# A change to a kernel

A Trainium2 kernel in raw Bass. Each change is traced through the code before it is run; then its result is given, and at the end why.

## The inputs

From the reference program:

~~~python
kernel_name = 'mk_xattn_ffn_d1_seqx_r8_581a45'
~~~

The reference program's inputs, by name, type and shape:

~~~text
x: float32 [16, 128, 256]
ctx_2048: float32 [16, 128, 256]
L0_xattn_theta_w: float32 [64, 128]
L0_xattn_theta_b: float32 [64]
L0_xattn_phi_w: float32 [64, 128]
L0_xattn_phi_b: float32 [64]
L0_xattn_g_w: float32 [64, 128]
L0_xattn_g_b: float32 [64]
L0_xattn_ln_gamma: float32 [64, 256]
L0_xattn_ln_beta: float32 [64, 256]
L0_xattn_out_w: float32 [128, 64]
L0_xattn_out_b: float32 [128]
L0_ffn_Wg: float32 [16, 256]
L0_ffn_W1: float32 [16, 176, 256]
L0_ffn_W3: float32 [16, 176, 256]
L0_ffn_W2: float32 [16, 256, 176]
L0_ffn_Ws1: float32 [352, 256]
L0_ffn_Ws3: float32 [352, 256]
L0_ffn_Ws2: float32 [256, 352]
~~~

## The kernel

This version passes the check below. Parts that the changes do not touch are left out, as marked.

~~~python
from contextlib import ExitStack
import numpy as np
import concourse.bass as bass
from concourse import mybir
ALU = mybir.AluOpType
ACT = mybir.ActivationFunctionType
AX = mybir.AxisListType
F32 = mybir.dt.float32
F16 = mybir.dt.float16
I32 = mybir.dt.int32
U32 = mybir.dt.uint32
P = 128
B = 16
T = 256
L = 64
NE = 16
NU = NE + 2
NF = 176
FC = NF // 2
NG = 4
TOPG = 2
TOPK = 4
EPS = 1e-5
# ... lines 24 to 45 stand in the diff
        def sem(name):
            return stack.enter_context(nc.semaphore(name))
        def span(at, n):
            return slice(at, at + n) if isinstance(at, int) else bass.ds(at, n)
        def wait(eng, s, n):
            if not isinstance(n, int) or n > 0:
                eng.wait_ge(s, n)
        def own_wait(eng):
            eng.nop(nofuse=True)
        par = sb("par", [P, NCOLS])
        hal = sb("hal", [P, 3 * P], F16)
        ident16, tri16, ones16 = hal[:, 0:P], hal[:, P:2 * P], hal[:, 2 * P:3 * P]
        def c(name, rows=P):
            a, b = COLS[name]
# ... lines 60 to 69 stand in the diff
        st1 = sb("st1", [P, B, 6])
        mv1 = sb("mv1", [P, B, 2])
        r1 = sb("r1", [P, B])
        xn = sb("xn", [P, 2, T])
        th = sb("th", [L, 2, T])
        ph = sb("ph", [L, 2, T])
        g_sb = sb("g_sb", [P, 2, 2 * L])
# ... lines 77 to 95 left out
        xn2 = sb("xn2", [P, 2, T])
        Q = 4
# ... lines 98 to 103 left out
        score = sb("score", [P, Q * NE])
# ... lines 105 to 108 left out
        gsel = sb("gsel", [P, Q * NG])
        gsub = sb("gsub", [P, Q * NG])
        masked = sb("masked", [P, Q * NE])
        top8 = sb("top8", [P, Q * 8])
        repl = sb("repl", [P, Q * NE])
        sel = sb("sel", [P, Q * NE])
# ... lines 115 to 130 stand in the diff
        nt_i = sb("nt_i", [P, NE], I32)
        nt_s = sb("nt_s", [P, NE], I32)
        nt_f = sb("nt_f", [P, NE])
        ntc = sb("ntc", [P, NE])
        te = sb("te", [1, NT])
        tst0 = sb("tst0", [1, NT])
# ... lines 137 to 142 stand in the diff
        hh = sb("hh", [P, 2, 2 * NF], F16)
# ... lines 144 to 154 stand in the diff
        par_in, ctx_in_s, wst_in0, wst_in1 = sem("par_in"), sem("ctx_loaded"), sem("wst_in0"), sem("wst_in1")
        x_in = [sem(f"x_in{i}") for i in range(4)]
        wst_in = [wst_in0, wst_in1]
        names = ("stat_done aggr_done r1_eps r1_done wg_hi wg_lo base_set xn_ready xc_ready tp_mm thph_ready g_mm g_ready s_mm max_ready "
                 "p_ready pt_mm pt_ready rs_ready t_mm tx_ready ts_done ta_done tmv_ready st_mm gmv_done vneg_ready "
# ... lines 160 to 173 stand in the diff
        def pipeline(eng, step):
            for s in range(FIRST):
                step(s, s)
            with eng.Fori(FIRST, LAST - 3, 4) as i:
                for v in range(4):
                    step(i + v, v)
            for s in range(LAST, STEPS):
                step(s, s % 4)
        def does(s, lag):
# ... lines 183 to 196 stand in the diff
            for u in range(2):
                step(0, u)
            with eng.Fori(1, B) as b:
                for u in range(2):
                    step(b, u)
# ... lines 202 to 205 left out
        U, H, Y = [TP, GP], [SP_, PT], [TS, HO]
        X16 = [b.bitcast(F16)[:, 0:4 * P] for b in (XB, LB)]
        H16 = [h.bitcast(F16)[0:FC, 0:4 * P] for h in H]
        block = stack.enter_context(nc.Block())
        @block.sync
        def _(sp):
# ... lines 212 to 217 left out
            for n in range(4):
                sp.dma_start(x3[:, 4 * n:4 * n + 4, :], xv[:, 4 * n:4 * n + 4, :]).then_inc(x_in[n], 16)
            sp.dma_start(c3, cv).then_inc(ctx_in_s, 16)
            def load_weights(e, j):
                wait(sp, S["wl_ready"], e - 1)
                sp.dma_start(wst13[:, j, :], w13_in[span(e, 1), :, :].rearrange("a p f -> (a p) f")).then_inc(wst_in[j], 16)
                sp.dma_start(wst2[:, j, :], w2_in[span(e, 1), :, :].rearrange("a p f -> (a p) f")).then_inc(wst_in[j], 16)
            for e in range(2):
                load_weights(e, e)
            with sp.Fori(2, NU - 1, 2) as e:
# ... lines 228 to 254 stand in the diff
            act.wait_ge(par_in, 32)
# ... lines 256 to 263 stand in the diff
                A(th[:, j, :], TP[0:L, 0:T], ACT.Identity, bias=c("thb", L))
                A(ph[:, j, :], TP[0:L, T:2 * T], ACT.Identity, bias=c("phb", L)).then_inc(S["thph_ready"], 1)
            def exps(b, j):
                act.wait_ge(S["max_ready"], b + 1)
                wait(act, S["pt_mm"], b - 1)
                wait(act, S["rs_ready"], b - 1)
# ... lines 270 to 273 left out
            def copy_pT(b, j):
                act.wait_ge(S["pt_mm"], b + 1)
                wait(act, S["t_mm"], b - 1)
                A(pT[:, j, :], PT, ACT.Copy).then_inc(S["pt_ready"], 1)
            def relu(b, j):
                act.wait_ge(S["ht_mm"], b + 1)
                wait(act, S["o_mm"], b - 1)
# ... lines 281 to 287 stand in the diff
                if does(s, 2):
                    high(s - 2, v % 2)
                if does(s, 0):
                    exps(s, v % 2)
                if does(s, 1):
                    relu(s - 1, (v + 1) % 2)
                if does(s, 0):
                    copy_pT(s, v % 2)
                weights_high(s, v)
                if routes(s, v):
                    act.wait_ge(S["route_z"], s - 1)
                    A(qe[:, :], qz[:, :], ACT.Exp).then_inc(S["route_e"], 4)
# ... lines 300 to 306 stand in the diff
                wait(act, G["ht_mm"], n - 1)
                A(hh[:, j, 0:NF], hid[:, j, :], ACT.Copy).then_inc(G["hhi_ready"], 1)
            def sstep(b, u):
                n = 2 * b + u
                if shared(n, 0):
# ... lines 312 to 326 stand in the diff
        @block.tensor
        def _(pe):
            mm, tr = nc.tensor.matmul, nc.tensor.transpose
            ident = c("ident")
            pe.wait_ge(par_in, 32)
            pe.wait_ge(ctx_in_s, 16)
            def project(b, j):
                wait(pe, S["thph_ready"], b)
                mm(TP[0:L, 0:T], c("thw"), ctx_all[:, span(b * T, T)], start=True, stop=True)
                pe.wait_ge(S["xn_ready"], b + 1)
                mm(TP[0:L, T:2 * T], c("phw"), xn[:, j, :], start=True, stop=True).then_inc(S["tp_mm"], 1)
                wait(pe, S["g_ready"], b)
# ... lines 339 to 363 left out
            def mean_all(b, j):
                pe.wait_ge(S["tmv_ready"], b + 1)
                mm(TS[:, 2 * L:2 * L + 2], c("mean"), tmv[:, j, :], start=True, stop=True).then_inc(S["st_mm"], 1)
            def transpose_h(b, j):
                pe.wait_ge(S["hpre_ready"], b + 1)
                wait(pe, S["xr_ready"], b)
                own_wait(pe)
                for h in range(2):
                    i = tr(HO[0:L, h * P:(h + 1) * P], hpre[:, j, h * L:(h + 1) * L], ident)
                i.then_inc(S["ht_mm"], 1)
            def project_out(b, j):
                pe.wait_ge(S["hr_ready"], b + 1)
                mm(HO[:, T:2 * T], c("outw", L), hr[:, j, :], start=True, stop=True).then_inc(S["o_mm"], 1)
            def transpose_rows(b):
# ... lines 378 to 384 stand in the diff
                wait(pe, S["lg_ready"], b)
                if u == 0 and (not isinstance(b, int) or b > 0):
                    pe.wait_ge(S["pre_read"], b)
                for k in range(4):
                    for w in range(2):
                        i = mm(LB[:, u * NE:(u + 1) * NE], xT_all[:, span((b * 4 + k) * P, P)],
# ... lines 391 to 402 left out
            def step(s, v):
                j, k = v % 2, (v + 1) % 2
                if does(s, 0):
                    project(s, j)
                if does(s, 1):
                    attend(s - 1, k)
                if does(s, 2):
                    transpose_rows(s - 2)
                if does(s, 0):
                    scores(s, j)
                if does(s, 1):
                    mean_all(s - 1, k)
                if does(s, 2):
                    if not isinstance(s, int) or s == 2:
                        pe.wait_ge(S["wg_lo"], 1)
                    router(s - 2, (v + 2) % 4)
                if does(s, 1):
                    transpose_h(s - 1, k)
                if does(s, 0):
                    transpose_p(s, j)
                if does(s, 1):
                    project_out(s - 1, k)
# ... lines 425 to 453 stand in the diff
            def sstep(b, u):
# ... lines 455 to 493 stand in the diff
                    dve.wait_ge(x_in[b // 4], 16)
                V.bn_stats(st1[:, b, :], x_all[:, b * T:(b + 1) * T]).then_inc(S["stat_done"], 1)
            for b in range(B):
# ... lines 497 to 503 stand in the diff
            V.scalar_tensor_tensor(wg16[:, :, NE:2 * NE], c("wg").rearrange("p (k e) -> p k e", e=NE), WS,
                                   wg16[:, :, 0:NE], ALU.mult, ALU.subtract).then_inc(S["wg_lo"], 1)
            dve.wait_ge(S["r1_done"], 1)
            def normalise(b, j):
                wait(dve, S["g_mm"], b - 1)
                V.tensor_scalar(xn[:, j, :], x_all[:, span(b * T, T)], mv1[:, span(b, 1), 0:1].rearrange("p a c -> p (a c)"),
                                r1[:, span(b, 1)], ALU.subtract, ALU.mult).then_inc(S["xn_ready"], 1)
            def values(b, j):
                dve.wait_ge(S["g_mm"], b + 1)
                wait(dve, S["t_mm"], b - 1)
                V.tensor_tensor(g_sb[:, j, :], GP[:, 0:2 * L], c("gb"), ALU.add).then_inc(S["g_ready"], 1)
            def row_max(b, j):
                dve.wait_ge(S["s_mm"], b + 1)
                wait(dve, S["p_ready"], b - 1)
# ... lines 518 to 540 left out
                V.scalar_tensor_tensor(hc[:, j, :], tx[:, j, :], gmv[:, j, 0:1], c("gamma"), ALU.subtract, ALU.mult).then_inc(S["hc_done"], 1)
# ... lines 542 to 545 left out
                V.scalar_tensor_tensor(hpre[:, j, :], hc[:, j, :], trs[:, j:j + 1], c("beta"), ALU.mult, ALU.add).then_inc(S["hpre_ready"], 1)
            def residual(b, j):
                dve.wait_ge(S["o_mm"], b + 1)
                dve.wait_ge(S["xc_ready"], b + 1)
                xs = x_all[:, span(b * T, T)]
                V.scalar_tensor_tensor(xs, HO[:, T:2 * T], c("outb"), xs, ALU.add, ALU.add).then_inc(S["xr_ready"], 1)
            def stats2(b, j):
                dve.wait_ge(S["xr_ready"], b + 1)
                own_wait(dve)
                V.bn_stats(st2[:, j, :], x_all[:, span(b * T, T)]).then_inc(S["st2_done"], 1)
                dve.wait_ge(S["st2_done"], b + 1)
                wait(dve, S["r2_ready"], b - 1)
                own_wait(dve)
                V.bn_aggr(mv2[:, j, :], st2[:, j, :]).then_inc(S["mv2_ready"], 1)
            def normalise2(b, j):
                dve.wait_ge(S["r2_ready"], b + 1)
                wait(dve, S["hi_ready"], b - 1)
                V.tensor_scalar(xn2[:, j, :], x_all[:, span(b * T, T)], mv2[:, j, 0:1], r2[:, j:j + 1],
# ... lines 564 to 570 stand in the diff
                V.tensor_copy(xT_all[:, span(b * 4 * P, 4 * P)], XB16).then_inc(S["xt_ready"], 1)
            def logits(b, u):
                dve.wait_ge(S["l_mm"], b + 1)
                V.tensor_scalar(lg[:, u * NE:(u + 1) * NE], LB[:, u * NE:(u + 1) * NE], 1 / WS, None, ALU.mult).then_inc(S["lg_ready"], 1)
# ... lines 575 to 584 stand in the diff
                def after(n):
                    dve.wait_ge(S["route_v"], r0 + n)
                def bc(a, n):
                    return a.unsqueeze(2).broadcast_to([P, a.shape[1], n])
                lg3, z3, e3, sc3, m3 = (rows3(a, NE) for a in (lg, qz, qe, score, masked))
                dve.wait_ge(S["lg_ready"], s - 1)
                V.tensor_reduce(qm[:, :], lg3, AX.X, ALU.max).then_inc(S["route_v"], 1)
                after(1)
                V.tensor_tensor(z3, lg3, bc(qm[:, :], NE), ALU.subtract).then_inc(S["route_z"], 4)
                dve.wait_ge(S["route_e"], s - 1)
                V.tensor_reduce(qs[:, :], e3, AX.X, ALU.add).then_inc(S["route_v"], 1)
                after(2)
                V.reciprocal(qr[:, :], qs[:, :]).then_inc(S["route_v"], 1)
                after(3)
                V.tensor_tensor(sc3, e3, bc(qr[:, :], NE), ALU.mult).then_inc(S["route_v"], 1)
                after(4)
                V.tensor_reduce(gmax[:, :], rows3(score, NG), AX.X, ALU.max).then_inc(S["route_v"], 1)
# ... lines 602 to 608 left out
                V.tensor_tensor(e4, other, own, ALU.is_equal).then_inc(S["route_v"], 1)
# ... lines 610 to 613 left out
                V.tensor_tensor(gcmp[:, :], gcmp[:, :], geq[:, :], ALU.add).then_inc(S["route_v"], 1)
                after(8)
                V.tensor_reduce(grank[:, :], gcmp[:, :].rearrange("p (g h) -> p g h", h=NG), AX.X, ALU.add).then_inc(S["route_v"], 1)
                after(9)
                V.tensor_scalar(gsel[:, :], grank[:, :], float(TOPG), None, ALU.is_lt)
                V.tensor_scalar(gsub[:, :], grank[:, :], float(TOPG), -1.0, ALU.is_lt, ALU.add).then_inc(S["route_v"], 1)
                after(10)
                mg, sg = rows3(masked, NG), rows3(score, NG)
                V.tensor_tensor(mg, sg, bc(gsel[:, :], NG), ALU.mult).then_inc(S["route_v"], 1)
                after(11)
                V.tensor_tensor(mg, mg, bc(gsub[:, :], NG), ALU.add).then_inc(S["route_v"], 1)
# ... lines 625 to 637 left out
                V.tensor_tensor(sel[:, :], masked[:, :], repl[:, :], ALU.subtract).then_inc(S["route_v"], 1)
                after(16)
                V.tensor_scalar(sel16[:, :], sel[:, :], 2.0, None, ALU.is_ge).then_inc(S["sel_ready"], 4)
                V.tensor_scalar(sel[:, :], sel[:, :], 2.0, None, ALU.is_ge).then_inc(S["route_v"], 1)
                after(17)
                V.tensor_tensor_scan(cum[:, :], c("carry"), sel[:, :], 0.0, ALU.mult, ALU.add).then_inc(S["route_v"], 1)
                after(18)
                V.tensor_tensor(cum[:, :], cum[:, :], sel[:, :], ALU.mult).then_inc(S["route_v"], 1)
                after(19)
                k4 = onek[:, :].rearrange("p (q k e) -> p q k e", q=Q, k=TOPK)
                v4 = onev[:, :].rearrange("p (q k e) -> p q k e", q=Q, k=TOPK)
                by_k = lambda a: rows3(a, NE).unsqueeze(2).broadcast_to([P, Q, TOPK, NE])
# ... lines 650 to 659 stand in the diff
                after(23)
                V.tensor_tensor(base[:, :], base[:, :], LB[:, 128:128 + NE], ALU.add).then_inc(S["pre_read"], 4)
                V.tensor_tensor(v4, k4, by_k(slot), ALU.mult).then_inc(S["route_v"], 1)
                after(24)
                V.tensor_reduce(slot_f[:, span(col, Q * TOPK)], onev[:, :].rearrange("p (q e) -> p q e", e=NE), AX.X, ALU.add).then_inc(S["route_v"], 4)
                after(RV)
                V.tensor_copy(slot_k[:, span(col, Q * TOPK)], slot_f[:, span(col, Q * TOPK)]).then_inc(S["slot_ready"], 4)
            def step(s, v):
                j, k = v % 2, (v + 1) % 2
                if does(s, 0):
                    normalise(s, j)
                if does(s, 2):
                    normalise2(s - 2, j)
                if does(s, 1):
                    latent(s - 1, k)
                if does(s, 0):
                    values(s, j)
                if does(s, 2):
                    low(s - 2, j)
                if does(s, 0):
                    row_max(s, j)
                if does(s, 1):
                    latent_norm(s - 1, k)
                if does(s, 2):
                    copy_xT(s - 2)
                if does(s, 1):
                    latent_out(s - 1, k)
                weights_low(s, v)
                if does(s, 2):
                    logits(s - 2, (v + 2) % 4)
                if does(s, 1):
                    residual(s - 1, k)
                    stats2(s - 1, k)
                if routes(s, v):
                    route(s)
            pipeline(dve, step)
            tv = [0]
            def link(i):
                tv[0] += 1
                i.then_inc(S["table_v"], 1)
                dve.wait_ge(S["table_v"], tv[0])
            dve.wait_ge(S["pre_read"], B)
            link(V.tensor_tensor(cnt[:, :], base[:, :], c("base"), ALU.subtract))
            V.tensor_copy(cnt_i[:, :], cnt[:, :]).then_inc(S["counts_ready"], 1)
# ... lines 704 to 711 left out
            ends = ntc[0:1, :].unsqueeze(1).broadcast_to([1, NT, NE])
            link(V.tensor_tensor(i3, ends, c("tau", 1).unsqueeze(2).broadcast_to([1, NT, NE]), ALU.is_le))
            link(V.tensor_reduce(te[:, :], i3, AX.X, ALU.add))
            link(V.tensor_tensor(c3, i3, ends, ALU.mult))
# ... lines 716 to 785 stand in the diff
            pool.wait_ge(par_in, 32)
            pool.wait_ge(S["aggr_done"], B)
            G.tensor_scalar(r1[:, :], mv1[:, :, 1:2].rearrange("p b c -> p (b c)"), EPS, None, ALU.add).then_inc(S["r1_eps"], 1)
            pool.wait_ge(S["r1_eps"], 1)
            G.tensor_tensor(r1[:, :], r1[:, :], c("half"), ALU.pow).then_inc(S["r1_done"], 1)
            pool.wait_ge(ctx_in_s, 16)
            half = c("half")[:, 0:1]
            for s in range(STEPS + 1):
                if does(s, 0):
                    b = s
                    pool.wait_ge(S["xn_ready"], b + 1)
                    xs = x_all[:, b * T:(b + 1) * T]
                    G.tensor_tensor(xs, xs, ctx_all[:, b * T:(b + 1) * T], ALU.add).then_inc(S["xc_ready"], 1)
                if does(s, 1):
# ... lines 800 to 802 left out
                    wait(pool, S["hpre_ready"], b - 1)
                    G.tensor_scalar(vpos[:, j:j + 1], vneg[:, j:j + 1], -1.0, EPS, ALU.mult, ALU.add).then_inc(S["v_done"], 1)
                    pool.wait_ge(S["v_done"], b + 1)
                    G.tensor_tensor(trs[:, j:j + 1], vpos[:, j:j + 1], half, ALU.pow).then_inc(S["trs_ready"], 1)
                    pool.wait_ge(S["mv2_ready"], b + 1)
                    wait(pool, S["xn2_ready"], b - 1)
                    G.tensor_scalar(v2[:, j:j + 1], mv2[:, j, 1:2], EPS, None, ALU.add).then_inc(S["v2_done"], 1)
                    pool.wait_ge(S["v2_done"], b + 1)
                    G.tensor_tensor(r2[:, j:j + 1], v2[:, j:j + 1], half, ALU.pow).then_inc(S["r2_ready"], 1)
                if s >= 6:
                    b = s - 6
                    if b % 4 == 0:
# ... lines 815 to 842 stand in the diff
    g = np.arange(NG)
    return {
        "ident": np.eye(P, dtype=np.float32),
        "mean": np.full((P, P), 1.0 / P, np.float32),
        "lower": tile(g[None, :] < g[:, None]),
# ... lines 848 to 853 stand in the diff
def kernel(x, ctx_2048, L0_xattn_theta_w, L0_xattn_theta_b, L0_xattn_phi_w, L0_xattn_phi_b, L0_xattn_g_w,
           L0_xattn_g_b, L0_xattn_ln_gamma, L0_xattn_ln_beta, L0_xattn_out_w, L0_xattn_out_b, L0_ffn_Wg,
           L0_ffn_W1, L0_ffn_W3, L0_ffn_W2, L0_ffn_Ws1, L0_ffn_Ws3, L0_ffn_Ws2):
    import concourse.bacc as bacc
    from concourse.bass_utils import run_bass_kernel_spmd
    f = lambda a: np.asarray(a)
# ... lines 860 to 865 left out
    consts.update({
        "gamma": latent(L0_xattn_ln_gamma), "beta": latent(L0_xattn_ln_beta),
        "gb": np.broadcast_to(np.tile(f(L0_xattn_g_b), 2), (P, 2 * L)),
# ... lines 869 to 877 left out
    w2 = np.concatenate([f(L0_ffn_W2), f(L0_ffn_Ws2).reshape(T, 2, NF).transpose(1, 0, 2)])
    w13 = np.concatenate([w1, w3], 1).transpose(0, 2, 1).reshape(NU, 2, P, UP1).transpose(0, 2, 1, 3).reshape(NU, P, 2 * UP1)
    w2 = w2.transpose(0, 2, 1).reshape(NU, 2, FC, T).transpose(0, 2, 1, 3).reshape(NU, FC, 2 * T)
# ... lines 881 to 889 left out
~~~

## The check

Each version is built for the chip and then run in the instruction-level simulator with its race detector on. The run must end, and the outputs must be finite and agree with the reference within bounds. A version can fail by a data race, a semaphore race, a deadlock, NaN or inf, wrong values, a read of memory that it has not written, or a refusal by the build. The simulator fills memory that was never written with NaN and refuses most reads of bytes that still belong to an earlier tile.

## Change 1, to the kernel above

~~~diff
--- before.py
+++ after.py
@@ -24,22 +24,26 @@
 WS = 64.0
 REGION = B * P + P
 NT = (B * P * TOPK + NE * (P - 1)) // P + 1
-NT += NT % 2
+NT += -NT % 4
 SLOTS = NE * REGION
 UP1 = 2 * NF
 W13 = 2 * 2 * UP1
 W2 = 2 * 2 * T
+WU = W13 + W2
+ROW32 = T + NE + 1
+ROW = 2 * ROW32
+TOKENS = B * P
 COLS = {}
 _at = 0
 for _n, _w in (("ident", P), ("mean", P), ("lower", NG * NG), ("rank", TOPK * NE), ("carry", 4 * NE),
-               ("base", NE), ("tau", NT), ("half", NE), ("gamma", 2 * L), ("beta", 2 * L), ("gb", 2 * L),
+               ("base", NE), ("token", B), ("pad", 1), ("tau", NT), ("half", NE), ("gamma", 2 * L), ("beta", 2 * L), ("gb", 2 * L),
                ("thw", L), ("phw", L), ("gw", L), ("wg", 2 * NE), ("outw", P), ("outb", 1), ("thb", 1), ("phb", 1)):
     COLS[_n] = (_at, _at + _w)
     _at += _w
 NCOLS = _at
 def build(nc, x, ctx_in, params, halves, w13_in, w2_in, out):
-    scatter_rows = nc.dram_tensor("slot_rows", (SLOTS, 2 * T), F16, kind="Internal").ap()
-    slot_y = nc.dram_tensor("slot_y", (NT * P, T), F32, kind="Internal").ap()
+    scatter_rows = nc.dram_tensor("slot_rows", (SLOTS + P, ROW), F16, kind="Internal").ap()
+    sums = [nc.dram_tensor(f"sums{j}", (TOKENS + P, T), F32, kind="Internal").ap() for j in range(2)]
     with ExitStack() as stack:
         def sb(name, shape, dt=F32):
             return stack.enter_context(nc.sbuf_tensor(name, shape, dt))
@@ -60,10 +64,9 @@
             return par[0:rows, a:b]
         x_all = sb("x_all", [P, B * T])
         ctx_all = sb("ctx_all", [P, B * T])
-        rows_all = sb("rows_all", [P, B * 2 * T], F16)
+        rows_all = sb("rows_all", [P, B * ROW], F16)
         xT_all = sb("xT_all", [P, B * 4 * P], F16)
-        w13 = sb("w13", [P, NU * W13], F16)
-        w2 = sb("w2", [FC, NU * W2], F16)
+        w = sb("w", [P, NU * WU], F16)
         wst13 = sb("wst13", [P, 2, 2 * UP1])
         wst2 = sb("wst2", [FC, 2, 2 * T])
         wg16 = sb("wg16", [P, 2, 2 * NE], F16)
@@ -115,16 +118,13 @@
         sel16 = sb("sel16", [P, Q * NE], F16)
         cum = sb("cum", [P, Q * NE])
         base = sb("base", [P, NE])
+        pad_rows = sb("pad_rows", [P, ROW32])
+        zero_sum = sb("zero_sum", [P, T])
         slot = sb("slot", [P, Q * NE])
         onek = sb("onek", [P, Q * TOPK * NE])
         onev = sb("onev", [P, Q * TOPK * NE])
         slot_f = sb("slot_f", [P, B * TOPK])
-        slot_c = sb("slot_c", [P, B * TOPK])
-        yslot_k = sb("yslot_k", [P, B * TOPK], U32)
         slot_k = sb("slot_k", [P, B * TOPK], U32)
-        wt_k = sb("wt_k", [P, B * TOPK])
-        zeros16 = sb("zeros16", [P, 2 * T], F16)
-        shift = sb("shift", [P, NE])
         cnt = sb("cnt", [P, NE])
         cnt_i = sb("cnt_i", [P, NE], I32)
         nt_a = sb("nt_a", [P, NE])
@@ -137,6 +137,7 @@
         trow = sb("trow", [1, NT])
         tval = sb("tval", [1, NT])
         row_i = sb("row_i", [1, NT], I32)
+        exp_e = sb("exp_e", [1, NT], I32)
         exp_i = sb("exp_i", [1, NT], I32)
         silu = sb("silu", [P, 2, NF])
         hid = sb("hid", [P, 2, NF])
@@ -144,11 +145,21 @@
         hT = sb("hT", [FC, 2, 4 * P], F16)
         m = NT * NE
         ind, indc = ctx_all[0:1, 0:m], ctx_all[0:1, m:2 * m]
-        xg = ctx_all[:, 2 * m:2 * m + 2 * T].bitcast(F16).rearrange("p (j c) -> p j c", j=2)
-        xT = ctx_all[:, 2 * m + 2 * T:2 * m + 4 * T].bitcast(F16).rearrange("p (j c) -> p j c", j=2)
-        y_sb = ctx_all[:, 2 * m + 4 * T:2 * m + 6 * T].rearrange("p (j c) -> p j c", j=2)
         RING = 4
-        yg = ctx_all[:, :].rearrange("p (r k t) -> p r k t", r=RING, k=TOPK)
+        META = NE + 1
+        _at = [0]
+        def reuse(n):
+            _at[0] += n
+            assert _at[0] <= B * T
+            return ctx_all[:, _at[0] - n:_at[0]]
+        meta = reuse(NT * META)
+        xg32 = reuse(RING * ROW32)
+        xg = xg32.bitcast(F16).rearrange("p (j c) -> p j c", j=RING)
+        xg32 = xg32.rearrange("p (j c) -> p j c", j=RING)
+        xT = reuse(2 * 2 * P).bitcast(F16).rearrange("p (j c) -> p j c", j=2)
+        y_sb = reuse(2 * T).rearrange("p (j c) -> p j c", j=2)
+        part = xT_all[:, :].bitcast(F32).rearrange("p (j b t) -> p j b t", j=2, t=T)
+        idx = sb("idx", [P, 2], U32)
         bank = [stack.enter_context(nc.psum_tensor(f"bank{i}", [P, 512], F32)) for i in range(8)]
         TP, GP, SP_, PT, TS, HO, XB, LB = [b[:, :] for b in bank]
         XB16 = XB.bitcast(F16)[:, 0:4 * P]
@@ -160,14 +171,20 @@
                  "v_done trs_ready hc_done hpre_ready ht_mm hr_ready o_mm xr_ready st2_done mv2_ready v2_done "
                  "r2_ready xn2_ready hi_ready lo_ready xt_mm xt_ready l_mm lg_ready wh_ready wl_ready "
                  "route_z route_e route_v sel_ready pre_mm pre_read slot_ready scattered zero_set counts_ready "
-                 "table_v yslot_ready table_ready tails_in gathered_all out_written acc_v").split()
+                 "table_v table_ready tails_in gathered_all out_written acc_v sums_zero meta_set idx_set hidden_used").split()
         S = {n: sem(n) for n in names}
-        gath = [sem(f"gathered{i}") for i in range(RING)]
+        part_in = [sem(f"part_in{n}") for n in range(2)]
         acc_done = sem("acc_done")
         FFN = "xt_mm xt_ready up_mm silu_ready h_ready hhi_ready hlo_ready ht_mm hT_ready dn_mm y_ready".split()
         SH = {n: sem(f"sh_{n}") for n in FFN}
         EX = {n: sem(f"ex_{n}") for n in FFN}
-        xg_in = [sem("xg_in0"), sem("xg_in1")]
+        LAG = {"xg_in": 0, "xt_ready": 1, "hlo_ready": 2, "hT_ready": 3}
+        RS = {n: [sem(f"ex_{n}{m}") for m in range(RING)] for n in LAG}
+        def ring_count(name, t, rel=None):
+            if isinstance(t, int):
+                return 16 * (t // RING + 1) + (16 if t % RING >= RING - LAG[name] else 0)
+            m = rel % RING
+            return 4 * (t - m) + 16 + (16 if m >= RING - LAG[name] else 0)
         y_out = [sem("y_out0"), sem("y_out1")]
         FIRST, LAST = 4, 16
         STEPS = B + 2
@@ -183,14 +200,15 @@
             return not isinstance(s, int) or 0 <= s - lag < B
         def routes(s, v):
             return v == 1 and (not isinstance(s, int) or s >= 5)
-        def expert_pipeline(eng, step):
-            for s in range(4):
-                step(s, s % 2)
-            with eng.Fori(4, NT - 1, 2) as i:
-                for v in range(2):
-                    step(i + v, v)
-            for s in range(NT, NT + 3):
-                step(s, s % 2)
+        def expert_pipeline(eng, step, lags=3):
+            for s in range(RING):
+                step(s, s, None)
+            with eng.Fori(RING, NT - RING + 1, RING) as i:
+                r = eng.snap(4 * i + 16)
+                for v in range(RING):
+                    step(i + v, v, r)
+            for s in range(NT, NT + lags):
+                step(s, s % RING, None)
         def has(s, lag):
             return not isinstance(s, int) or 0 <= s - lag < NT
         def shared_pipeline(eng, step):
@@ -228,27 +246,42 @@
                 load_weights(e, 0)
                 load_weights(e + 1, 1)
             sp.wait_ge(S["zero_set"], 1)
+            for j in range(2):
+                sp.dma_start(sums[j].rearrange("(b p) t -> p b t", p=P),
+                             zero_sum[:, :].unsqueeze(1).broadcast_to([P, B + 1, T])).then_inc(S["sums_zero"], 16)
+            sp.dma_start(scatter_rows[SLOTS:SLOTS + P, :], pad_rows[:, :].bitcast(F16)).then_inc(S["tails_in"], 16)
             sp.wait_ge(S["counts_ready"], 1)
             with sp.Fori(0, NE) as e:
-                n = sp.value_load(cnt_i[0:1, span(e, 1)], min_val=0, max_val=B * P)
-                sp.dma_start(scatter_rows[bass.ds(e * REGION + n, P), :], zeros16[:, :]).then_inc(S["tails_in"], 16)
-            sp.wait_ge(S["tails_in"], 16 * NE)
+                n = sp.value_load(cnt_i[0:1, span(e, 1)], min_val=0, max_val=TOKENS)
+                sp.dma_start(scatter_rows[bass.ds(e * REGION + n, P), :], pad_rows[:, :].bitcast(F16)).then_inc(S["tails_in"], 16)
+            sp.wait_ge(S["tails_in"], 16 * (NE + 1))
             sp.wait_ge(S["scattered"], 16 * B * TOPK)
             sp.wait_ge(S["table_ready"], 1)
-            def load_tile(t, j):
-                wait(sp, EX["xt_mm"], t - 1)
-                r = sp.value_load(row_i[0:1, span(t, 1)], min_val=0, max_val=SLOTS - P)
-                sp.dma_start(xg[:, j, :], scatter_rows[bass.ds(r, P), :]).then_inc(xg_in[j], 16)
-            for t in range(2):
+            def load_tile(t, v):
+                if not isinstance(t, int) or t >= RING:
+                    sp.wait_ge(RS["xt_ready"][v], ring_count("xt_ready", t - RING, v))
+                r = sp.value_load(row_i[0:1, span(t, 1)], min_val=0, max_val=SLOTS)
+                sp.dma_start(xg[:, v, :], scatter_rows[bass.ds(r, P), :]).then_inc(RS["xg_in"][v], 16)
+            for t in range(RING):
                 load_tile(t, t)
-            with sp.Fori(2, NT - 1, 2) as t:
-                load_tile(t, 0)
-                load_tile(t + 1, 1)
-            ov = out.rearrange("b p t -> (b p) t")
-            with sp.Fori(0, B) as b:
-                sp.wait_ge(acc_done, b + 1)
-                sp.dma_start(ov[bass.ds(b * P, P), :], x_all[:, span(b * T, T)]).then_inc(S["out_written"], 16)
-            sp.wait_ge(S["out_written"], 16 * B)
+            with sp.Fori(RING, NT - RING + 1, RING) as t:
+                for v in range(RING):
+                    load_tile(t + v, v)
+            for j in range(2):
+                sp.wait_ge(y_out[j], 8 * NT)
+            sv = [a[0:TOKENS, :].rearrange("(b p) t -> p b t", p=P) for a in sums]
+            ov = out.rearrange("b p t -> p b t")
+            CB = 4
+            for n in range(B // CB):
+                for j in range(2):
+                    if n >= 2:
+                        sp.wait_ge(acc_done, n - 1)
+                    sp.dma_start(part[:, j, CB * (n % 2):CB * (n % 2) + CB, :], sv[j][:, CB * n:CB * n + CB, :]).then_inc(part_in[n % 2], 16)
+            for n in range(B // CB):
+                sp.wait_ge(acc_done, n + 1)
+                sp.dma_start(ov[:, CB * n:CB * n + CB, :],
+                             x_all[:, CB * n * T:CB * (n + 1) * T].rearrange("p (b t) -> p b t", t=T)).then_inc(S["out_written"], 16)
+            sp.wait_ge(S["out_written"], 16 * B // CB)
         @block.scalar
         def _(act):
             A = nc.scalar.activation
@@ -256,8 +289,8 @@
             def weights_high(s, v):
                 j = v % 2
                 act.wait_ge(wst_in[j], 16 * s + 32 - 16 * j)
-                A(w13[:, span(s * W13, 2 * UP1)], wst13[:, j, :], ACT.Copy, scale=WS)
-                A(w2[:, span(s * W2, 2 * T)], wst2[:, j, :], ACT.Copy, scale=WS).then_inc(S["wh_ready"], 1)
+                A(w[:, span(s * WU, 2 * UP1)], wst13[:, j, :], ACT.Copy, scale=WS)
+                A(w[0:FC, span(s * WU + W13, 2 * T)], wst2[:, j, :], ACT.Copy, scale=WS).then_inc(S["wh_ready"], 1)
             def theta_phi(b, j):
                 act.wait_ge(S["tp_mm"], b + 1)
                 wait(act, S["s_mm"], b - 1)
@@ -281,7 +314,7 @@
                 A(hr[:, j, :], HO[0:L, 0:T], ACT.Relu).then_inc(S["hr_ready"], 1)
             def high(b, j):
                 act.wait_ge(S["xn2_ready"], b + 1)
-                A(rows_all[:, span(b * 2 * T, T)], xn2[:, j, :], ACT.Copy).then_inc(S["hi_ready"], 1)
+                A(rows_all[:, span(b * ROW, T)], xn2[:, j, :], ACT.Copy).then_inc(S["hi_ready"], 1)
             def step(s, v):
                 if does(s, 0):
                     theta_phi(s, v % 2)
@@ -300,7 +333,6 @@
             pipeline(act, step)
             def gate(G, n, j):
                 act.wait_ge(G["up_mm"], n + 1)
-                wait(act, G["h_ready"], n - 1)
                 A(silu[:, j, :], U[j][:, 0:NF], ACT.Silu, scale=1 / WS).then_inc(G["silu_ready"], 1)
             def hidden_high(G, n, j):
                 act.wait_ge(G["h_ready"], n + 1)
@@ -312,15 +344,16 @@
                     gate(SH, n, u)
                     hidden_high(SH, n, u)
             shared_pipeline(act, sstep)
-            def estep(s, v):
+            def estep(s, v, r):
                 k = (v + 1) % 2
                 if has(s, 1):
                     gate(EX, s - 1, k)
                 if has(s, 3):
                     t = s - 3
+                    e = act.value_load(exp_e[0:1, span(t, 1)], min_val=0, max_val=NE - 1)
                     act.wait_ge(EX["dn_mm"], t + 1)
                     wait(act, y_out[k], 8 * (t - k))
-                    A(y_sb[:, k, :], Y[k][:, 0:T], ACT.Copy, scale=1 / WS).then_inc(EX["y_ready"], 1)
+                    A(y_sb[:, k, :], Y[k][:, 0:T], ACT.Copy, scale=meta[:, span(t * META + e, 1)]).then_inc(EX["y_ready"], 1)
                 if has(s, 1):
                     hidden_high(EX, s - 1, k)
             expert_pipeline(act, estep)
@@ -378,7 +411,7 @@
                 pe.wait_ge(S["lo_ready"], b + 1)
                 wait(pe, S["xt_ready"], b)
                 for k in range(4):
-                    i = tr(XB16[:, k * P:(k + 1) * P], rows_all[:, span(b * 2 * T + k * P, P)], ident16)
+                    i = tr(XB16[:, k * P:(k + 1) * P], rows_all[:, span(b * ROW + k * P, P)], ident16)
                 i.then_inc(S["xt_mm"], 1)
             def router(b, u):
                 pe.wait_ge(S["xt_ready"], b + 1)
@@ -425,29 +458,23 @@
                 if routes(s, v):
                     count(s)
             pipeline(pe, step)
-            def up(G, n, j, xt, wcol):
-                first = True
-                for part, wpart in ((0, 0), (0, 1), (1, 0)):
-                    for k in range(2):
-                        i = mm(U[j][:, 0:UP1], xt(2 * part + k), w13[:, span(wcol + (2 * wpart + k) * UP1, UP1)],
-                               start=first, stop=part == 1 and k == 1)
-                        first = False
-                i.then_inc(G["up_mm"], 1)
-            def transpose_hidden(G, n, j):
-                pe.wait_ge(G["hlo_ready"], n + 1)
-                wait(pe, G["hT_ready"], n - 1)
+            def up(done, j, xt, wcol):
+                for k in range(2):
+                    for wpart, part in ((0, 0), (0, 1), (1, 0)):
+                        i = mm(U[j][:, 0:UP1], xt(2 * part + k), w[:, span(wcol + (2 * wpart + k) * UP1, UP1)],
+                               start=k == 0 and (wpart, part) == (0, 0), stop=k == 1 and wpart == 1)
+                i.then_inc(done, 1)
+            def transpose_hidden(done, j):
                 for k in range(4):
                     i = tr(H16[j][:, k * P:(k + 1) * P], hh[:, j, k * FC:(k + 1) * FC], ident16)
-                i.then_inc(G["ht_mm"], 1)
-            def down(G, n, j, y, wcol, start, stop):
-                pe.wait_ge(G["hT_ready"], n + 1)
-                first = start
-                for part, wpart in ((0, 0), (0, 1), (1, 0)):
-                    for k in range(2):
+                i.then_inc(done, 1)
+            def down(done, j, y, wcol, start, stop):
+                for k in range(2):
+                    for wpart, part in ((0, 0), (0, 1), (1, 0)):
                         i = mm(y[:, 0:T], hT[:, j, (2 * part + k) * P:(2 * part + k + 1) * P],
-                               w2[:, span(wcol + (2 * wpart + k) * T, T)], start=first, stop=stop and part == 1 and k == 1)
-                        first = False
-                i.then_inc(G["dn_mm"], 1)
+                               w[0:FC, span(wcol + W13 + (2 * wpart + k) * T, T)],
+                               start=start and k == 0 and (wpart, part) == (0, 0), stop=stop and k == 1 and wpart == 1)
+                i.then_inc(done, 1)
             pe.wait_ge(S["wl_ready"], NU)
             for n in ("thph_ready", "g_ready", "p_ready", "pt_ready", "gmv_done", "xr_ready", "xt_ready", "pre_read"):
                 pe.wait_ge(S[n], B)
@@ -455,39 +482,45 @@
                 n = 2 * b + u
                 if shared(n, 0):
                     wait(pe, SH["h_ready"], n - 1)
-                    up(SH, n, u, lambda k: xT_all[:, span((b * 4 + k) * P, P)], (NE + u) * W13)
+                    up(SH["up_mm"], u, lambda k: xT_all[:, span((b * 4 + k) * P, P)], (NE + u) * WU)
                 if shared(n, 1):
-                    transpose_hidden(SH, n - 1, 1 - u)
+                    pe.wait_ge(SH["hlo_ready"], n)
+                    wait(pe, SH["hT_ready"], n - 2)
+                    transpose_hidden(SH["ht_mm"], 1 - u)
                 if shared(n, 2):
                     if u == 0:
                         wait(pe, SH["y_ready"], b - 1)
-                    down(SH, n - 2, u, Y[0], (NE + u) * W2, start=u == 0, stop=u == 1)
+                    pe.wait_ge(SH["hT_ready"], n - 1)
+                    down(SH["dn_mm"], u, Y[0], (NE + u) * WU, start=u == 0, stop=u == 1)
             shared_pipeline(pe, sstep)
             pe.wait_ge(S["table_ready"], 1)
             pe.wait_ge(SH["y_ready"], B)
-            def estep(s, v):
+            def estep(s, v, r):
                 k = (v + 1) % 2
+                def ready(name, lag):
+                    t = s - lag
+                    pe.wait_ge(RS[name][(v - lag) % RING], ring_count(name, t) if r is None else r)
+                if has(s, 3):
+                    e = pe.value_load(exp_i[0:1, span(s - 3, 1)], min_val=0, max_val=(NE - 1) * WU)
+                    ready("hT_ready", 3)
+                    down(EX["dn_mm"], k, Y[k], e, start=True, stop=True)
                 if has(s, 0):
-                    pe.wait_ge(xg_in[v], 8 * (s - v) + 16)
-                    wait(pe, EX["xt_ready"], s - 1)
+                    ready("xg_in", 0)
                     for q in range(4):
-                        i = tr(X16[v][:, q * P:(q + 1) * P], xg[:, v, q * P:(q + 1) * P], ident16)
+                        i = tr(X16[v % 2][:, q * P:(q + 1) * P], xg[:, v, q * P:(q + 1) * P], ident16)
                     i.then_inc(EX["xt_mm"], 1)
                 if has(s, 1):
-                    e = pe.value_load(exp_i[0:1, span(s - 1, 1)], min_val=0, max_val=NE - 1)
-                    pe.wait_ge(EX["xt_ready"], s)
-                    wait(pe, EX["h_ready"], s - 2)
-                    up(EX, s - 1, k, lambda q: xT[:, k, q * P:(q + 1) * P], e * W13)
+                    e = pe.value_load(exp_i[0:1, span(s - 1, 1)], min_val=0, max_val=(NE - 1) * WU)
+                    ready("xt_ready", 1)
+                    up(EX["up_mm"], k, lambda q: xT[:, k, q * P:(q + 1) * P], e)
                 if has(s, 2):
-                    transpose_hidden(EX, s - 2, v)
-                if has(s, 3):
-                    e = pe.value_load(exp_i[0:1, span(s - 3, 1)], min_val=0, max_val=NE - 1)
-                    wait(pe, EX["y_ready"], s - 4)
-                    down(EX, s - 3, k, Y[k], e * W2, start=True, stop=True)
+                    ready("hlo_ready", 2)
+                    transpose_hidden(EX["ht_mm"], v % 2)
             expert_pipeline(pe, estep)
         @block.vector
         def _(dve):
             V = nc.vector
+            rows32 = rows_all[:, :].bitcast(F32).rearrange("p (b c) -> p b c", c=ROW32)
             rows3 = lambda a, n: a[:, :].rearrange("p (q e) -> p q e", e=n)
             for b in range(B):
                 if b % 4 == 0:
@@ -497,7 +530,14 @@
                 dve.wait_ge(S["stat_done"], b + 1)
                 V.bn_aggr(mv1[:, b, :], st1[:, b, :]).then_inc(S["aggr_done"], 1)
             dve.wait_ge(par_in, 32)
-            V.memset(zeros16[:, :], 0.0).then_inc(S["zero_set"], 1)
+            for name, lag in LAG.items():
+                for m in range(RING - lag, RING):
+                    dve.sem_inc(RS[name][m], 16)
+            V.memset(pad_rows[:, :], 0.0).then_inc(S["meta_set"], 1)
+            V.memset(zero_sum[:, :], 0.0)
+            V.tensor_copy(rows32[:, :, ROW32 - 1:ROW32].bitcast(U32), c("token").unsqueeze(2))
+            dve.wait_ge(S["meta_set"], 1)
+            V.tensor_copy(pad_rows[:, ROW32 - 1:ROW32].bitcast(U32), c("pad")).then_inc(S["zero_set"], 1)
             V.tensor_scalar(wg16[:, :, 0:NE], c("wg").rearrange("p (k e) -> p k e", e=NE), WS, None, ALU.mult).then_inc(S["wg_hi"], 1)
             V.tensor_copy(base[:, :], c("base")).then_inc(S["base_set"], 1)
             dve.wait_ge(S["wg_hi"], 1)
@@ -564,7 +604,7 @@
                                 ALU.subtract, ALU.mult).then_inc(S["xn2_ready"], 1)
             def low(b, j):
                 dve.wait_ge(S["hi_ready"], b + 1)
-                V.tensor_tensor(rows_all[:, span(b * 2 * T + T, T)], xn2[:, j, :], rows_all[:, span(b * 2 * T, T)],
+                V.tensor_tensor(rows_all[:, span(b * ROW + T, T)], xn2[:, j, :], rows_all[:, span(b * ROW, T)],
                                 ALU.subtract).then_inc(S["lo_ready"], 1)
             def copy_xT(b):
                 dve.wait_ge(S["xt_mm"], b + 1)
@@ -575,10 +615,10 @@
             def weights_low(s, v):
                 j = v % 2
                 dve.wait_ge(S["wh_ready"], s + 1)
-                V.scalar_tensor_tensor(w13[:, span(s * W13 + 2 * UP1, 2 * UP1)], wst13[:, j, :], WS,
-                                       w13[:, span(s * W13, 2 * UP1)], ALU.mult, ALU.subtract)
-                V.scalar_tensor_tensor(w2[:, span(s * W2 + 2 * T, 2 * T)], wst2[:, j, :], WS,
-                                       w2[:, span(s * W2, 2 * T)], ALU.mult, ALU.subtract).then_inc(S["wl_ready"], 1)
+                V.scalar_tensor_tensor(w[:, span(s * WU + 2 * UP1, 2 * UP1)], wst13[:, j, :], WS,
+                                       w[:, span(s * WU, 2 * UP1)], ALU.mult, ALU.subtract)
+                V.scalar_tensor_tensor(w[0:FC, span(s * WU + W13 + 2 * T, 2 * T)], wst2[:, j, :], WS,
+                                       w[0:FC, span(s * WU + W13, 2 * T)], ALU.mult, ALU.subtract).then_inc(S["wl_ready"], 1)
             RV = 28
             def route(s):
                 r0 = (s - 5) * (RV // 4)
@@ -650,10 +690,8 @@
                 V.tensor_tensor(k4, by_k(cum), c("rank").rearrange("p (k e) -> p k e", k=TOPK).unsqueeze(1).broadcast_to([P, Q, TOPK, NE]),
                                 ALU.is_equal).then_inc(S["route_v"], 1)
                 after(20)
-                V.tensor_tensor(v4, k4, by_k(score), ALU.mult).then_inc(S["route_v"], 1)
-                after(21)
+                V.tensor_tensor(rows32[:, span(s - 5, Q), T:T + NE], sc3, rows3(sel, NE), ALU.mult).then_inc(S["route_v"], 2)
                 col = (s - 5) * TOPK
-                V.tensor_reduce(wt_k[:, span(col, Q * TOPK)], onev[:, :].rearrange("p (q e) -> p q e", e=NE), AX.X, ALU.add).then_inc(S["route_v"], 1)
                 dve.wait_ge(S["pre_mm"], s - 1)
                 V.tensor_tensor(rows3(slot, NE), LB[:, 64:64 + Q * NE].rearrange("p (q e) -> p q e", e=NE),
                                 base[:, :].unsqueeze(1).broadcast_to([P, Q, NE]), ALU.add).then_inc(S["route_v"], 1)
@@ -716,70 +754,58 @@
             link(V.tensor_reduce(tst0[:, :], c3, AX.X, ALU.max))
             link(V.tensor_tensor(trow[:, :], c("tau", 1), tst0[:, :], ALU.subtract))
             link(V.tensor_scalar(trow[:, :], trow[:, :], float(P), None, ALU.mult))
-            link(V.scalar_tensor_tensor(trow[:, :], te[:, :], float(REGION), trow[:, :], ALU.mult, ALU.add))
             link(V.tensor_scalar(tval[:, :], te[:, :], float(NE), None, ALU.is_lt))
             link(V.tensor_tensor(trow[:, :], trow[:, :], tval[:, :], ALU.mult))
+            link(V.scalar_tensor_tensor(trow[:, :], te[:, :], float(REGION), trow[:, :], ALU.mult, ALU.add))
             link(V.tensor_tensor(te[:, :], te[:, :], tval[:, :], ALU.mult))
             link(V.tensor_copy(row_i[:, :], trow[:, :]))
-            V.tensor_copy(exp_i[:, :], te[:, :]).then_inc(S["table_ready"], 1)
-            link(V.memset(shift[:, :], 0.0))
-            link(V.tensor_scalar(shift[:, 1:NE], nt_f[:, 0:NE - 1], float(P), float(-REGION), ALU.mult, ALU.add))
-            s3 = ctx_all[:, 0:B * TOPK * NE].rearrange("p (s e) -> p s e", e=NE)
-            link(V.tensor_tensor(s3, slot_f[:, :].unsqueeze(2).broadcast_to([P, B * TOPK, NE]),
-                                 c("base").unsqueeze(1).broadcast_to([P, B * TOPK, NE]), ALU.is_ge))
-            link(V.tensor_tensor(s3, s3, shift[:, :].unsqueeze(1).broadcast_to([P, B * TOPK, NE]), ALU.mult))
-            link(V.tensor_reduce(slot_c[:, :], s3, AX.X, ALU.add))
-            link(V.tensor_tensor(slot_c[:, :], slot_c[:, :], slot_f[:, :], ALU.add))
-            V.tensor_copy(yslot_k[:, :], slot_c[:, :]).then_inc(S["yslot_ready"], 1)
+            V.tensor_copy(exp_e[:, :], te[:, :])
+            V.tensor_scalar(exp_i[:, :], te[:, :], float(WU), None, ALU.mult).then_inc(S["table_ready"], 1)
             def hidden(G, n, j):
                 dve.wait_ge(G["silu_ready"], n + 1)
-                wait(dve, G["hlo_ready"], n - 1)
                 V.scalar_tensor_tensor(hid[:, j, :], U[j][:, NF:UP1], 1 / WS, silu[:, j, :], ALU.mult, ALU.mult).then_inc(G["h_ready"], 1)
-            def hidden_low(G, n, j):
+            def hidden_low(G, n, j, done, by):
                 dve.wait_ge(G["hhi_ready"], n + 1)
-                V.tensor_tensor(hh[:, j, NF:2 * NF], hid[:, j, :], hh[:, j, 0:NF], ALU.subtract).then_inc(G["hlo_ready"], 1)
-            def copy_hT(G, n, j):
+                V.tensor_tensor(hh[:, j, NF:2 * NF], hid[:, j, :], hh[:, j, 0:NF], ALU.subtract).then_inc(done, by)
+            def copy_hT(G, n, j, done, by):
                 dve.wait_ge(G["ht_mm"], n + 1)
                 wait(dve, G["dn_mm"], n - 1)
-                V.tensor_copy(hT[:, j, :], H16[j]).then_inc(G["hT_ready"], 1)
+                V.tensor_copy(hT[:, j, :], H16[j]).then_inc(done, by)
             def sstep(b, u):
                 n = 2 * b + u
                 if shared(n, 0):
                     hidden(SH, n, u)
                 if shared(n, 1):
-                    copy_hT(SH, n - 1, 1 - u)
+                    copy_hT(SH, n - 1, 1 - u, SH["hT_ready"], 1)
                 if shared(n, 0):
-                    hidden_low(SH, n, u)
+                    hidden_low(SH, n, u, SH["hlo_ready"], 1)
                 if u == 1 and shared(n, 2):
                     dve.wait_ge(SH["dn_mm"], n - 1)
                     xs = x_all[:, span((b - 1) * T, T)]
                     V.scalar_tensor_tensor(xs, Y[0][:, 0:T], 1 / WS, xs, ALU.mult, ALU.add).then_inc(SH["y_ready"], 1)
             shared_pipeline(dve, sstep)
-            def estep(s, v):
+            def estep(s, v, r):
                 k = (v + 1) % 2
                 if has(s, 0):
                     dve.wait_ge(EX["xt_mm"], s + 1)
+                    V.tensor_copy(meta[:, span(s * META, META)], xg32[:, v, T:ROW32])
                     wait(dve, EX["up_mm"], s - 1)
-                    V.tensor_copy(xT[:, v, :], X16[v]).then_inc(EX["xt_ready"], 1)
+                    V.tensor_copy(xT[:, v % 2, :], X16[v % 2]).then_inc(RS["xt_ready"][v], 16)
                 if has(s, 1):
                     hidden(EX, s - 1, k)
                 if has(s, 2):
-                    copy_hT(EX, s - 2, v)
+                    copy_hT(EX, s - 2, v % 2, RS["hT_ready"][(v - 2) % RING], 16)
                 if has(s, 1):
-                    hidden_low(EX, s - 1, k)
+                    hidden_low(EX, s - 1, k, RS["hlo_ready"][(v - 1) % RING], 16)
             expert_pipeline(dve, estep)
-            with dve.Fori(0, B - RING + 1, RING) as i:
-                for r in range(RING):
-                    b = i + r
-                    dve.wait_ge(gath[r], 16 * TOPK + i * (16 * TOPK // RING))
-                    xs = x_all[:, span(b * T, T)]
-                    for k in range(TOPK):
-                        n = V.scalar_tensor_tensor(xs, yg[:, r, k, :], wt_k[:, span(b * TOPK + k, 1)], xs, ALU.mult, ALU.add)
-                        if k < TOPK - 1:
-                            n.then_inc(S["acc_v"], 1)
-                            dve.wait_ge(S["acc_v"], b * (TOPK - 1) + k + 1)
-                        else:
-                            n.then_inc(acc_done, 1)
+            CB = 4
+            for n in range(B // CB):
+                dve.wait_ge(part_in[n % 2], 32 * (n // 2 + 1))
+                xs = x_all[:, CB * n * T:CB * (n + 1) * T]
+                pj = [part[:, j, CB * (n % 2):CB * (n % 2) + CB, :].rearrange("p b t -> p (b t)") for j in range(2)]
+                V.scalar_tensor_tensor(xs, pj[0], 1 / WS, xs, ALU.mult, ALU.add).then_inc(S["acc_v"], 1)
+                dve.wait_ge(S["acc_v"], n + 1)
+                V.scalar_tensor_tensor(xs, pj[1], 1 / WS, xs, ALU.mult, ALU.add).then_inc(acc_done, 1)
         @block.gpsimd
         def _(pool):
             G = nc.gpsimd
@@ -815,28 +841,25 @@
                         pool.wait_ge(S["slot_ready"], b + 4)
                     for k in range(TOPK):
                         G.indirect_dma_start(scatter_rows, bass.IndirectOffsetOnAxis(ap=slot_k[:, b * TOPK + k:b * TOPK + k + 1], axis=0),
-                                             rows_all[:, b * 2 * T:(b + 1) * 2 * T], None).then_inc(S["scattered"], 16)
+                                             rows_all[:, b * ROW:(b + 1) * ROW], None).then_inc(S["scattered"], 16)
             for b in range(STEPS + 1 - 6, B):
                 if b % 4 == 0:
                     pool.wait_ge(S["slot_ready"], b + 4)
                 for k in range(TOPK):
                     G.indirect_dma_start(scatter_rows, bass.IndirectOffsetOnAxis(ap=slot_k[:, b * TOPK + k:b * TOPK + k + 1], axis=0),
-                                         rows_all[:, b * 2 * T:(b + 1) * 2 * T], None).then_inc(S["scattered"], 16)
-            def write_tile(t, j):
+                                         rows_all[:, b * ROW:(b + 1) * ROW], None).then_inc(S["scattered"], 16)
+            pool.wait_ge(S["sums_zero"], 32)
+            def add_tile(t, j):
                 pool.wait_ge(EX["y_ready"], t + 1)
-                pool.dma_start(slot_y[span(t * P, P), :], y_sb[:, j, :]).then_inc(y_out[j], 16)
+                wait(pool, y_out[j], 8 * (t - j))
+                G.tensor_copy(idx[:, j:j + 1], meta[:, span(t * META + NE, 1)].bitcast(U32)).then_inc(S["idx_set"], 1)
+                pool.wait_ge(S["idx_set"], t + 1)
+                own_wait(pool)
+                G.indirect_dma_start(sums[j], bass.IndirectOffsetOnAxis(ap=idx[:, j:j + 1], axis=0),
+                                     y_sb[:, j, :], None, compute_op=ALU.add).then_inc(y_out[j], 16)
             with pool.Fori(0, NT - 1, 2) as t:
-                write_tile(t, 0)
-                write_tile(t + 1, 1)
-            for j in range(2):
-                pool.wait_ge(y_out[j], 8 * NT)
-            pool.wait_ge(S["yslot_ready"], 1)
-            for b in range(B):
-                r = b % RING
-                wait(pool, acc_done, b - RING + 1)
-                for k in range(TOPK):
-                    G.indirect_dma_start(yg[:, r, k, :], None, slot_y,
-                                         bass.IndirectOffsetOnAxis(ap=yslot_k[:, b * TOPK + k:b * TOPK + k + 1], axis=0)).then_inc(gath[r], 16)
+                add_tile(t, 0)
+                add_tile(t + 1, 1)
 def constants():
     k = np.arange(P)
     tile = lambda a: np.broadcast_to(np.asarray(a, np.float32).reshape(1, -1), (P, np.asarray(a).size))
@@ -848,6 +871,8 @@
         "rank": tile(np.repeat(np.arange(1, TOPK + 1), NE)),
         "carry": tile(np.tile(np.arange(NE) > 0, 4)),
         "base": tile(np.arange(NE) * REGION),
+        "token": (k[:, None] + P * np.arange(B)[None, :]).astype(np.float32),
+        "pad": (TOKENS + k[:, None]).astype(np.float32),
         "tau": tile(np.arange(NT)),
         "half": np.full((P, NE), -0.5, np.float32),
     }, np.concatenate([np.eye(P), k[:, None] < k[None, :], np.ones((P, P))], 1).astype(np.float16)
~~~

### Trace

1. Hunks in order.
 - Constants: `NT` rounding, `WU`, `ROW32`, `ROW`, columns `token` and `pad`; DRAM `scatter_rows` gains P rows, and `sums[0..1]` replaces `slot_y`.
 - SBUF: `rows_all` widened, `w` merges `w13` and `w2`; `pad_rows`, `zero_sum`, `exp_e`, `idx` added; five tiles removed; `ctx_all` carved again; `part` lies over `xT_all`.
 - Semaphores: `part_in`, the ring sets `RS`, `sums_zero`, `meta_set`, `idx_set`; `gath` and `yslot_ready` go.
 - SP: zeroing, tails, a four-deep tile ring, reload of sums, output. ACT: `w`, `ROW`, weighted y, one wait dropped.
 - PE: matmul order, step order, several waits dropped. DVE: pad setup, weights into rows, table, meta copy, final add. Pool: accumulating scatter.
 - `constants` gains the two columns.

2. Sizes. `NT` = (8192+2032)//128+1 = 80, and -80 % 4 = 0, so 80. `w` takes 18·2432·2 = 87552 bytes, as 50688+36864 did. Growth is rows_all 1088, pad_rows 1092, zero_sum 1024, exp_e 320, columns 68 and idx 8, less 1856 removed: 1744 bytes. The rest of the total is partly unprinted, so no sum is formed. `ctx_all`: 1360+1092+512+512 = 3476 of 4096. `part` needs 2·8·256 = 4096 floats, and `xT_all` has 8192 halves, an exact fit.

3. Does `ctx_all` reuse collide with `ind` and `indc` (columns 0 to 2559)? SP waits `table_ready`, which is raised by the last table op, after `c3` was reduced under `link`. DVE writes meta later still. Closed by `sp.wait_ge(S["table_ready"], 1)`.

4. Who writes each part of a row? High halves come from ACT, low halves from DVE, weights from `V.tensor_tensor(rows32[:, span(s - 5, Q), T:T + NE], ...)`, tokens from the early copy. At s=5 the span is blocks 0 to 3. Pool scatters these after `slot_ready`, which is raised later by DVE. `route_v` rises 20→22 through the increment of 2, then slot makes 23, so `after(23)` holds. `sel` is already 0/1 by `after(17)`.

5. Pads. `pad_rows` is memset with `meta_set`, waited for, then the pad column is written with `zero_set`. `zero_sum` precedes that on the same FIFO engine. A real tile's tail rows carry zero weight and token 2048+k. For te=16, trow is zeroed by tval and then gets 16·2176 = 34816 = `SLOTS`, the block SP filled; r plus P ends exactly at SLOTS+P. The total 16·(NE+1) counts that extra DMA.

6. Token bits travel as fp32 subnormals through `V.tensor_copy(meta[...], xg32[...])`. Would they flush? The Trainium skill's page on DVE scalar operands treats subnormals as exactly handled by the fp32 ALU (linear in bit pattern) in raw-bit mode; for a plain fp32 copy it does not say. No printed line flushes them. Pool then reads the word as U32, below 2^24, so exact. The weight words also cross DRAM declared F16; a low half may look like an F16 NaN, but these are same-type DMA copies and no compute reads those columns as F16: transposes use 0 to 511 only. Whether the simulator objects to such bits in a DMA is not shown, so this stays a residual risk.

7. Ring counts. `dve.sem_inc` gives 16 to the last `lag` members. Tile 0 of xt_ready: 16. Tile 3: 16+16 = 32, and the formula gives 32. In the loop at i=4, v=0, lag 3: t=1, member 1, has 16+16 = 32 = 4·4+16 = r. At v=3, lag 3: t=4, member 0, second increment, 32 = r. Last: s=80, t=77, member 1: 16+20·16 = 336, formula 16·20+16 = 336. SP at i=4, v=3: 4·(3-3)+16+16 = 32, which is tile 3. All extra and later increments of `xt_ready`, `hlo_ready` and `hT_ready` come from DVE in order, so none of their waits is met by a foreign increment.

8. Dropped waits on PE. X16 rewritten at s needs the copy of s-2; PE waited `xt_ready` for s-2 at step s-1. U rewritten by up(s-1) needs hidden(s-3); xt_ready(s-1) comes at DVE step s-1, after hidden(s-3) at step s-2. H16 at s needs copy_hT(s-4), waited for by down(s-4) at step s-1. Y rewritten by down(s-3) needs ACT's y(s-5): ACT at step s-2 does y(s-5), then `hidden_high(EX, s-3)`, which leads through hhi, hlo, ht_mm and hT_ready(s-3) to that down. Each removed wait is covered.

9. Dropped waits elsewhere. `gate` writes silu after up_mm(n); in both phases PE's up follows hidden(n-2), by `wait(pe, SH["h_ready"], n - 1)` or step 8. `hid` rewriting needs hidden_low(n-2), which had waited for ACT's `hhi_ready`; PE waits for that `hlo_ready` before up(n), whose `up_mm` leads through ACT's `gate` to the `silu_ready` that hidden(n) waits for. The phase change is held by `SH["y_ready"], B`.

10. Deadlock of the new order? At PE step s: down(s-3) needs DVE step s-1's copy_hT(s-3), fed by PE's step s-1 transpose. xt_ready(s-1) and hlo(s-2) also belong to DVE step s-1. ACT at step s-1 needs down(s-4), issued at PE step s-1. No cycle. Pool waits `sums_zero`, whose DMAs depend only on early DVE work and the weight loads.

11. Matmul flags: the first of six has start, the last is k=1, wpart 1 with stop; the (part, wpart) pairs are the same set. One start per bank, except the shared pair, where only u=0 starts. Offsets: exp_i ≤ 15·2432, exact in fp32; `w[0:FC, ... W13 ...]` matches the writes.

12. ACT y: `scale=meta[:, span(t * META + e, 1)]` is an fp32 [P,1] pointer, which the ScalarE page allows. The 1/WS it drops reappears in both final adds. exp_e is written before table_ready; ACT's first load at s=3 follows up_mm ≥ 3, hence table_ready.

13. Accumulation. The DMA page warns about duplicate indices in one scatter and overlapping accumulates. One tile is one expert, so real tokens are distinct; pads 2048+k differ per row. Successive DMAs into `sums[j]` are separated by `wait(pool, y_out[j], 8 * (t - j))`: t=2 waits 16, t=78 waits 624. The two parities use different tensors. The same wait guards `idx`; `idx_set` guards its read. ACT's y_sb rewrite waits y_out too.

14. Ending. SP waits 640 on each y_out before reading sums. Chunk n=2 reuses the half of n=0 after acc_done 1; part_in counts 32, then 64. Old `xT_all` readers finished before the expert phase. `out_written` is 4·16 = 64. DVE's second add waits `acc_v`.

15. Names: the DVE function's loop makes `m` a local; its left-out lines 704 to 711 are unseen, so no finding rests there.

16. Weighing: no fault follows from printed lines. The riskiest new access is the accumulating scatter into `sums[j]`; `wait(pool, y_out[j], 8 * (t - j))` closes it. Residual doubt is token and weight bits viewed as other dtypes. Forecast: the version should pass.

Verdict before the run: it passes the check (chance of passing: 75 in 100).

### Result

The version produced NaN or inf.

~~~text
NonfiniteError: rows_all has 20 nan elements, 0.02861721611721612%
~~~

## Trying a fix

Step 6 names this fault as its residual risk. The message's 20 NaNs are 0.0286% of 128·546 = 69888 F16 elements, one scatter's block of `rows_all`. The DMAs need an F32 view, where weights, token words and finite F16 pairs all stay finite.

~~~diff
--- before.py
+++ after.py
@@ -43,5 +43,5 @@
 NCOLS = _at
 def build(nc, x, ctx_in, params, halves, w13_in, w2_in, out):
-    scatter_rows = nc.dram_tensor("slot_rows", (SLOTS + P, ROW), F16, kind="Internal").ap()
+    scatter_rows = nc.dram_tensor("slot_rows", (SLOTS + P, ROW32), F32, kind="Internal").ap()
     sums = [nc.dram_tensor(f"sums{j}", (TOKENS + P, T), F32, kind="Internal").ap() for j in range(2)]
     with ExitStack() as stack:
@@ -250,9 +250,9 @@
                 sp.dma_start(sums[j].rearrange("(b p) t -> p b t", p=P),
                              zero_sum[:, :].unsqueeze(1).broadcast_to([P, B + 1, T])).then_inc(S["sums_zero"], 16)
-            sp.dma_start(scatter_rows[SLOTS:SLOTS + P, :], pad_rows[:, :].bitcast(F16)).then_inc(S["tails_in"], 16)
+            sp.dma_start(scatter_rows[SLOTS:SLOTS + P, :], pad_rows[:, :]).then_inc(S["tails_in"], 16)
             sp.wait_ge(S["counts_ready"], 1)
             with sp.Fori(0, NE) as e:
                 n = sp.value_load(cnt_i[0:1, span(e, 1)], min_val=0, max_val=TOKENS)
-                sp.dma_start(scatter_rows[bass.ds(e * REGION + n, P), :], pad_rows[:, :].bitcast(F16)).then_inc(S["tails_in"], 16)
+                sp.dma_start(scatter_rows[bass.ds(e * REGION + n, P), :], pad_rows[:, :]).then_inc(S["tails_in"], 16)
             sp.wait_ge(S["tails_in"], 16 * (NE + 1))
             sp.wait_ge(S["scattered"], 16 * B * TOPK)
@@ -262,5 +262,5 @@
                     sp.wait_ge(RS["xt_ready"][v], ring_count("xt_ready", t - RING, v))
                 r = sp.value_load(row_i[0:1, span(t, 1)], min_val=0, max_val=SLOTS)
-                sp.dma_start(xg[:, v, :], scatter_rows[bass.ds(r, P), :]).then_inc(RS["xg_in"][v], 16)
+                sp.dma_start(xg32[:, v, :], scatter_rows[bass.ds(r, P), :]).then_inc(RS["xg_in"][v], 16)
             for t in range(RING):
                 load_tile(t, t)
@@ -842,5 +842,5 @@
                     for k in range(TOPK):
                         G.indirect_dma_start(scatter_rows, bass.IndirectOffsetOnAxis(ap=slot_k[:, b * TOPK + k:b * TOPK + k + 1], axis=0),
-                                             rows_all[:, b * ROW:(b + 1) * ROW], None).then_inc(S["scattered"], 16)
+                                             rows_all[:, :].bitcast(F32)[:, b * ROW32:(b + 1) * ROW32], None).then_inc(S["scattered"], 16)
             for b in range(STEPS + 1 - 6, B):
                 if b % 4 == 0:
@@ -848,5 +848,5 @@
                 for k in range(TOPK):
                     G.indirect_dma_start(scatter_rows, bass.IndirectOffsetOnAxis(ap=slot_k[:, b * TOPK + k:b * TOPK + k + 1], axis=0),
-                                         rows_all[:, b * ROW:(b + 1) * ROW], None).then_inc(S["scattered"], 16)
+                                         rows_all[:, :].bitcast(F32)[:, b * ROW32:(b + 1) * ROW32], None).then_inc(S["scattered"], 16)
             pool.wait_ge(S["sums_zero"], 32)
             def add_tile(t, j):
~~~

An F32 word is NaN or inf only if its upper half is 0x7F80 or above, sign aside, and finite F16 stops at 0x7BFF. Weights are finite fp32 and token words subnormal, so every row DMA reads finite values. Row bytes, addresses, semaphore counts and space stay as they were. The remaining risk is a fault behind this first stop: the accumulating scatter, the ring counts or the subnormal token copy. Chance of passing: 82 in 100.

The patched version passed the check.

The pass confirms the F32 view of the row DMAs: scatters, tail and pad writes, and tile loads. It does not prove each hunk alone, and the patched version was not run on a chip. The patch only quiets the check: the program does the same work as before. It moves the same bytes between the same places and gives up no overlap and no part of the change. The printed code shows no further place to mend.

## Why change 1 failed

The rule that the two runs bear out is that the simulator judges a DMA operand by the dtype it is accessed as, whatever wrote the bytes. Before the change a row held only `2 * T` halves that ACT and DVE had written as F16, and the weights stayed in the separate fp32 tile `wt_k`. Transposes read only halves 0 to 511, so the NaN patterns would not harm a chip (not run).

On a chip. Only the checker objects to this; by the code and the pages no harm to the result on a chip follows (not run).

The trace in hindsight. Step 6 reached the place and left it: "a low half may look like an F16 NaN, but these are same-type DMA copies and no compute reads those columns as F16". It left open whether the simulator judges a DMA operand, although the check lists NaN or inf as a failure. It also never counted. A block carries 128·4 = 512 selected weights, whose low halves are arbitrary mantissa bits. Since 2046 of 65536 F16 patterns are NaN, about 16 are expected in each block. `G.indirect_dma_start(scatter_rows, ...)` runs 64 times over 16 blocks, which made the message nearly certain if DMA sources are checked. Step 16 kept the point as "Residual doubt" and should have ranked it first, above the accumulating scatter.

Step 6 raised a second doubt, flushing of integer token bits carried as fp32 subnormals. The patched version still carries them through `V.tensor_copy(meta[...], xg32[...])` and passed, so the simulator shows no such fault. Step 2's 1744 bytes and step 7's counts recount correctly.

To carry over. When a change packs fp32 words into a tile or DRAM tensor declared F16, check the dtype by which every DMA accesses those words, because this simulator reports F16 NaN patterns in a block even where no compute reads them. Count how many arbitrary low halves one transfer holds: about one in 32 is a NaN pattern.
